# A change to a kernel

A Trainium2 kernel in raw Bass. Each change is traced through the code before it is run; then its result is given, and at the end why.

## The inputs

The reference program's inputs, by name, type and shape:

~~~text
L0_attn_x: float32 [1, 1024, 256]
L0_attn_Wq: float32 [16, 256, 16]
L0_attn_bq: float32 [16, 16]
L0_attn_Wk: float32 [16, 256, 16]
L0_attn_bk: float32 [16, 16]
L0_attn_Wv: float32 [16, 256, 16]
L0_attn_bv: float32 [16, 16]
L0_attn_Wo: float32 [256, 256]
L0_attn_bo: float32 [256]
L0_ffn_router_w: float32 [32, 256]
L0_ffn_router_b: float32 [32]
L0_ffn_gate_w: float32 [32, 192, 256]
L0_ffn_up_w: float32 [32, 192, 256]
L0_ffn_down_w: float32 [32, 256, 192]
L0_ffn_shared_gate_w: float32 [192, 256]
L0_ffn_shared_up_w: float32 [192, 256]
L0_ffn_shared_down_w: float32 [256, 192]
L1_attn_wq: float32 [256, 256]
L1_attn_wk: float32 [256, 256]
L1_attn_wv: float32 [256, 256]
L1_attn_wo: float32 [256, 256]
L1_ffn_w_norm: float32 [256]
L1_ffn_w_router: float32 [256, 32]
L1_ffn_w_gate: float32 [32, 256, 176]
L1_ffn_w_up: float32 [32, 256, 176]
L1_ffn_w_down: float32 [32, 176, 256]
L1_ffn_sw_gate: float32 [256, 704]
L1_ffn_sw_up: float32 [256, 704]
L1_ffn_sw_down: float32 [704, 256]
L1_ffn_w_shared_gate: float32 [256, 1]
~~~

## The kernel

This version passes the check below. Parts that the changes do not touch are left out, as marked.

~~~python
import numpy as np
import concourse.bass as bass
from concourse import mybir
from contextlib import ExitStack
F32 = mybir.dt.float32
BF16 = mybir.dt.bfloat16
I32 = mybir.dt.int32
U32 = mybir.dt.uint32
ALU = mybir.AluOpType
ACT = mybir.ActivationFunctionType
AX = mybir.AxisListType
P = 128
T = 1024
NT = T // P
D = 256
KD = D // P
H = 16
DH = D // H
HG = 4
NG = H // HG
CH = 512
NC = T // CH
TPC = CH // P
E = 32
K = 4
SCALE = DH ** -0.5
LN_EPS = 1e-5
RMS_EPS = 1e-6
BIG = 1.0e30
SKIP = float(1 << 20)
CAP = 128
PARTS = 3
Q_PARTS = ((0, 3, 0), (3, 3, 1), (6, 1, 2))
K_PARTS = ((0, 3), (3, 3), (6, 1))
NPROD = 7
KQ = NPROD * DH
NSH = 2
KX = KQ + NSH
ONES_AT = KQ // 32 * 32
INTER = (192, 176)
CHUNK = (96, 88)
SHARED = (192, 704)
TILES = (64, 32)
E0 = (0, TILES[0])
R0 = (0, TILES[0] // 4)
NR = (E, E + 1)
RING = 4
SLOTS_AT = D
GATES_AT = D + K
TOKEN_AT = D + 2 * K
W = TOKEN_AT + 1
def exp_steps():
    return [(c, b) for c in range(NC) for b in range(TPC * (c + 1))]
STEPS = exp_steps()
NSTEP = len(STEPS)
def max_units():
    units = []
    for i in range(NT):
        if i >= TPC:
            units += [(0, i, hh, 1, 0, CH) for hh in range(HG)]
        w = (i % TPC + 1) * P
        n = {1: 4, 2: 2, 3: 1, 4: 1}[w // P]
        units += [(1, i, hh, n, (i // TPC) * CH, w) for hh in range(0, HG, n)]
    return units
MAX_UNITS = max_units()
NMAX = len(MAX_UNITS)
RB = 3
PB = 3
# ... lines 69 to 89 left out
SCHEDULE = schedule()
UNITS = [x for x in SCHEDULE if x[0] in ("max", "rows", "turn")]
UNIT_NO = {x: n for n, x in enumerate(UNITS)}
EMPTIED = [sum(y[0] != "rows" for y in UNITS[:n + 1]) for n in range(len(UNITS))]
ROWS_DONE = [sum(y[0] == "rows" for y in UNITS[:n + 1]) for n in range(len(UNITS))]
DIAGONAL = [b >= TPC * c for c, b in STEPS]
def masked_steps(st):
    g, s = divmod(st, NSTEP)
    return g * sum(DIAGONAL) + sum(DIAGONAL[:s + 1])
class Chain:
    def __init__(self, eng, sem):
        self.eng, self.sem, self.n = eng, sem, 0
    def step(self, ins):
        self.n += 1
        ins.then_inc(self.sem, 1)
    def wait(self):
        self.eng.wait_ge(self.sem, self.n)
    def link(self, ins):
        self.step(ins)
        self.wait()
def build(nc, a, out):
    ctx = ExitStack()
    with ctx:
        sems = {}
        def S(name):
            if name not in sems:
                sems[name] = ctx.enter_context(nc.semaphore(name))
            return sems[name]
        def sb(name, shape, dt=F32):
            return ctx.enter_context(nc.sbuf_tensor(name, shape, dt))
        qk_parts = [nc.dram_tensor(f"qk_parts{L}", (2, PARTS, DH, H, T), BF16).ap() for L in range(2)]
        slot_rows = [nc.dram_tensor(f"slot_rows{L}", (TILES[L] * P, W), F32).ap() for L in range(2)]
        acc = [[nc.dram_tensor(f"acc{L}_{x}", (T + P, D), F32).ap() for x in range(2)] for L in range(2)]
# ... lines 123 to 129 left out
        before = sb("before", [P, P], BF16)
# ... lines 131 to 140 left out
        bias_v = sb("bias_v", [P, D])
        bias_o = sb("bias_o", [P, D])
        cos_t = sb("cos_t", [P, T])
        sin_t = sb("sin_t", [P, T])
        V = sb("V", [P, NT, H, 32])
        w_sgu = sb("w_sgu", [P, KD, 2 * SHARED[1]])
        w_sdn = sb("w_sdn", [P, 8, D])
        w_rt = sb("w_rt", [P, KD, E + 1])
        b_rt = sb("b_rt", [P, E])
        w_nm = sb("w_nm", [P, D])
        QA = sb("QA", [P, H, T], BF16)
        KA = sb("KA", [P, H, T], BF16)
        X = sb("X", [P, 10240])
# ... lines 154 to 165 left out
        KAf = KA[:, :, :].rearrange("p h t -> p (h t)").bitcast(F32)
        rows = X[:, 0:RING * W].rearrange("p (r n) -> p r n", r=RING)
        rowsT = X[:, 1088:1600].rearrange("p (r k n) -> p r k n", r=2, k=KD)
        eact = X[:, 1600:2112].rearrange("p (r n) -> p r n", r=2)
        esilu = X[:, 2112:2624].rearrange("p (r n) -> p r n", r=2)
        erows = X[:, 2624:3136].rearrange("p (r n) -> p r n", r=2)
        ssilu = X[:, 3072:4096].rearrange("p (r n) -> p r n", r=2)
        shout = X[:, 4096:6144].rearrange("p (t n) -> p t n", t=NT)
        sum_odd = X[:, 6144:8192].rearrange("p (t n) -> p t n", t=NT)
        onehot = X[:, 8192:9216].rearrange("p (t k e) -> p t k e", t=NT, k=K)
        prod = X[:, 9216:10240].rearrange("p (t k e) -> p t k e", t=NT, k=K)
        w_gu = KAf[:, 0:RING * 2 * KD * INTER[0]].rearrange("p (r n) -> p r n", r=RING)
        w_dn = KAf[:, RING * 768:RING * 768 + RING * 2 * D].rearrange("p (r n) -> p r n", r=RING)
        empty = sb("empty", [P, W])
        own_first = sb("own_first", [P, RING])
        pause = sb("pause", [P, RING])
        own = sb("own", [P, RING])
        mine = sb("mine", [P, RING, K])
        egate = sb("egate", [P, RING])
# ... lines 185 to 194 left out
        gate = sb("gate", [P, NT, K])
# ... lines 196 to 209 left out
        ps = ctx.enter_context(nc.psum_tensor("ps", [P, 8, CH], F32))
        block = ctx.enter_context(nc.Block())
        @block.sync
        def _(sp):
# ... lines 214 to 217 left out
            def attention_weights(L):
                sp.dma_start(w_qkv[:, :, :, :], a[f"qkv{L}"].rearrange("a (k p) n -> p a k n", p=P))\
                  .then_inc(S(f"w_qkv{L}"), 16)
            def output_weights(L):
                sp.dma_start(w_o[:, :, :], a[f"wo{L}"].rearrange("(k p) n -> p k n", p=P)).then_inc(S(f"w_o{L}"), 16)
            def row_of(dst, name, sem):
                n = dst.shape[1]
                sp.dma_start(dst[:, :], a[name].rearrange("(o n) -> o n", o=1).broadcast_to([P, n])).then_inc(sem, 16)
            def expert_constants(L):
                n = 2 * SHARED[L]
                sp.dma_start(w_rt[:, :, 0:NR[L]], a[f"router{L}"].rearrange("(k p) n -> p k n", p=P))\
                  .then_inc(S(f"w_router{L}"), 16)
                sp.dma_start(w_sgu[:, :, 0:n], a[f"sgu{L}"]).then_inc(S(f"w_shared{L}"), 16)
                sp.dma_start(w_sdn[0:CHUNK[L], 0:SHARED[L] // CHUNK[L], :],
                             a[f"sdn{L}"].rearrange("(c p) n -> p c n", p=CHUNK[L])).then_inc(S(f"w_shared{L}"), 16)
            def empty_slots(L, i):
                sp.dma_start(slot_rows[L][i * P:(i + 8) * P, :].rearrange("(t p) d -> p t d", p=P),
                             empty[:, :].rearrange("p (o d) -> p o d", o=1).broadcast_to([P, 8, W]))\
                  .then_inc(S(f"slots_empty{L}"), 16)
            def zero_sums(L):
                sp.dma_start(acc[L][0][T:T + P, :], empty[:, 0:D]).then_inc(S(f"acc_start{L}"), 16)
                sp.dma_start(acc[L][1].rearrange("(t p) d -> p t d", p=P),
                             empty[:, 0:D].rearrange("p (o d) -> p o d", o=1).broadcast_to([P, NT + 1, D]))\
                  .then_inc(S(f"acc_start{L}"), 16)
# ... lines 242 to 244 left out
            for L in range(2):
# ... lines 246 to 248 left out
                for m in range(KD):
# ... lines 250 to 255 left out
                    if m == 0:
                        sp.wait_ge(S("consts" if L == 0 else "k_ones1"), 1)
                    for g in range(2 * m, 2 * m + 2):
                        hs = slice(HG * g, HG * (g + 1))
# ... lines 260 to 282 left out
                        for i in range(16 * g, 16 * g + 16, 8):
                            empty_slots(0, i)
                        empty_slots(1, 8 * g)
                if L == 0:
                    zero_sums(0)
                    zero_sums(1)
                ng, nd = KD * 2 * INTER[L], 2 * D
                def weights_in(r, e):
                    sp.dma_start(w_gu[:, r, 0:ng], a[f"gu{L}"][bass.ds(e, 1)].rearrange("o p n -> (o p) n"))\
                      .then_inc(S(f"w_gu_{r}"), 16)
                    sp.dma_start(w_dn[0:CHUNK[L], r, 0:nd], a[f"dn{L}"][bass.ds(e, 1)].rearrange("o p n -> (o p) n"))\
                      .then_inc(S(f"w_dn_{r}"), 16)
                def experts_of(i):
                    if L == 1:
                        return [i + r for r in range(RING)]
                    return [sp.value_load(texp_i[0:1, bass.ds(i + r, 1)], min_val=0, max_val=E - 1)
                            for r in range(RING)]
                sp.wait_ge(S(f"attn_proj{L}"), NT)
# ... lines 301 to 306 left out
                with sp.Fori(RING, TILES[L] - RING + 1, RING) as i0:
                    for r, e in enumerate(experts_of(i0)):
                        sp.wait_ge(S("e_down"), E0[L] + i0 + (r - RING + 1))
                        weights_in(r, e)
                for x in range(2):
                    sp.wait_ge(S(f"added_{x}"), 16 * (E0[L] + TILES[L]) // 2)
                for n in range(NC):
                    for x, dst in enumerate((shout, sum_odd)):
# ... lines 315 to 325 left out
        def _(pool):
# ... lines 327 to 358 left out
            for L in range(2):
# ... lines 360 to 386 left out
                def add_rows(blk, r):
                    i = blk * RING + r
                    pool.wait_ge(S("e_sb"), E0[L] + i + 1)
                    pool.tensor_tensor(pause[:, r:r + 1], empty[:, 0:1], empty[:, 1:2], ALU.add).then_inc(S("e_seen"), 1)
                    pool.wait_ge(S(f"acc_start{L}"), 16 * 3)
                    pool.indirect_dma_start(
                        out=acc[L][r % 2], out_offset=bass.IndirectOffsetOnAxis(ap=token[:, r:r + 1], axis=0),
                        in_=erows[:, r % 2, :], in_offset=None,
                        compute_op=ALU.add).then_inc(S(f"added_{r % 2}"), 16)
# ... lines 396 to 401 left out
        def _(pe):
            pe.wait_ge(S("consts"), 1)
            def transposes(tag, src, ready):
                for n in range(NC):
                    pe.wait_ge(*ready[n])
                    for k in range(KD):
                        for i in range(TPC):
                            mm = pe.transpose(ps[:, KD * n + k, i * P:(i + 1) * P],
                                              src[:, TPC * n + i, k * P:(k + 1) * P], identf[:, :])
                        mm.then_inc(S(f"xTp_{tag}"), 1)
            for L in range(2):
# ... lines 413 to 513 left out
                    if i >= 4:
                        pe.wait_ge(S(f"ao_sb{L}"), i - 3)
                    for k in range(KD):
                        mm = pe.matmul(ps[:, 4 + i % 4, 0:D], xT[:, k, i * P:(i + 1) * P], w_o[:, k, :],
                                       start=(k == 0), stop=(k == KD - 1))
                    mm.then_inc(S(f"attn_proj{L}"), 1)
                C = CHUNK[L]
                transposes(f"f{L}", xn, [(S(f"xn_f{L}"), TPC * (n + 1)) for n in range(NC)])
                pe.wait_ge(S(f"w_router{L}"), 16)
                pe.wait_ge(S(f"xT_f{L}"), KD * NC)
                pe.wait_ge(S(f"ao_sb{L}"), NT)
                for i in range(NT):
                    for k in range(KD):
                        mm = pe.matmul(ps[:, 4, i * NR[L]:(i + 1) * NR[L]], xT[:, k, i * P:(i + 1) * P],
                                       w_rt[:, k, 0:NR[L]], start=(k == 0), stop=(k == KD - 1))
                mm.then_inc(S(f"logits_ps{L}"), 1)
                pe.wait_ge(S(f"w_shared{L}"), 32)
                nsc = SHARED[L] // C
                def shared_up(u):
                    n, j = divmod(u, nsc)
                    if u >= 2:
                        pe.wait_ge(S(f"s_act{L}"), u - 1)
                    for x in range(2):
                        col = x * SHARED[L] + j * C
                        for k in range(KD):
                            mm = pe.matmul(ps[0:C, 2 * (u % 2) + x, :], w_sgu[:, k, col:col + C],
                                           xT[:, k, n * CH:(n + 1) * CH], start=(k == 0), stop=(k == KD - 1))
                    mm.then_inc(S(f"s_gu{L}"), 1)
                shared_up(0)
                shared_up(1)
                pe.wait_ge(S(f"picked{L}"), 1)
                for i in range(NT):
                    for j in range(i + 1):
                        mm = pe.matmul(ps[:, 5, i * E:(i + 1) * E], (ones if j < i else before)[:, :],
                                       picked[:, j, :], start=(j == 0), stop=(j == i))
                for j in range(NT):
# ... lines 550 to 552 left out
                for u in range(2, nsc * NC):
                    shared_up(u)
                actv = acts[:, 0:nsc * T].rearrange("p (c t) -> p c t", c=nsc)
                for i in range(NT):
                    pe.wait_ge(S(f"s_act{L}"), nsc * (i // TPC + 1))
                    if i >= 2:
                        pe.wait_ge(S(f"sh_sb{L}"), i - 1)
                    for j in range(nsc):
                        mm = pe.matmul(ps[:, 6 + i % 2, 0:D], actv[0:C, j, i * P:(i + 1) * P],
                                       w_sdn[0:C, j, :], start=(j == 0), stop=(j == nsc - 1))
                    mm.then_inc(S(f"sh_down{L}"), 1)
                I2 = INTER[L]
                def e_transpose(blk, r, first):
                    i = blk * RING + r
                    pe.wait_ge(S(f"rows_{r}"), 16 * (R0[L] + blk + 1))
                    if not (first and r < 2):
                        pe.wait_ge(S("rowsT"), E0[L] + i - 1)
                    for k in range(KD):
                        mm = pe.transpose(ps[:, r % 2, k * P:(k + 1) * P], rows[:, r, k * P:(k + 1) * P], identf[:, :])
                    mm.then_inc(S("e_tr"), 1)
                def e_up(blk, r, first):
                    i = blk * RING + r
                    pe.wait_ge(S("rowsT"), E0[L] + i + 1)
                    pe.wait_ge(S(f"w_gu_{r}"), 16 * (R0[L] + blk + 1))
                    if not (first and r < 2):
                        pe.wait_ge(S("e_act"), E0[L] + i - 1)
                    for x in range(2):
                        for j in range(2):
                            for k in range(KD):
                                col = (k * 2 + x) * I2 + j * C
                                mm = pe.matmul(ps[0:C, 2 + r % 2, (2 * x + j) * P:(2 * x + j + 1) * P],
                                               w_gu[:, r, col:col + C], rowsT[:, r % 2, k, :],
                                               start=(k == 0), stop=(k == KD - 1))
                    mm.then_inc(S("e_up"), 1)
                def e_down(blk, r, first):
                    i = blk * RING + r
                    pe.wait_ge(S("e_act"), E0[L] + i + 1)
                    pe.wait_ge(S(f"w_dn_{r}"), 16 * (R0[L] + blk + 1))
                    if not (first and r < 2):
                        pe.wait_ge(S("e_sb"), E0[L] + i - 1)
                    for j in range(2):
                        mm = pe.matmul(ps[:, 4 + r % 2, 0:D], eact[0:C, r % 2, j * P:(j + 1) * P],
                                       w_dn[0:C, r, j * D:(j + 1) * D], start=(j == 0), stop=(j == 1))
                    mm.then_inc(S("e_down"), 1)
                def e_block(blk, first, last):
                    for r in range(RING):
                        if not (last and r == RING - 1):
                            e_transpose(blk + (r + 1) // RING, (r + 1) % RING, first and r + 1 < RING)
                        e_up(blk, r, first)
                        if not (first and r == 0):
                            e_down(blk + (-1 if r == 0 else 0), (r - 1) % RING, first)
                pe.wait_ge(S(f"logits_sb{L}"), 1)
                pe.wait_ge(S(f"dest_done{L}"), 1)
                pe.wait_ge(S(f"s_act{L}"), nsc * NC)
                pe.wait_ge(S(f"sh_sb{L}"), NT)
                e_transpose(0, 0, True)
# ... lines 609 to 614 left out
        def _(act):
            for L in range(2):
                def xT_copy(tag):
                    for n in range(NC):
                        for k in range(KD):
                            u = KD * n + k
                            act.wait_ge(S(f"xTp_{tag}"), u + 1)
                            nc.scalar.activation(xT[:, k, n * CH:(n + 1) * CH], ps[:, u, :], ACT.Copy)\
                              .then_inc(S(f"xT_{tag}"), 1)
                xT_copy(f"a{L}")
                if L == 0:
                    act.wait_ge(S("bias_qkv"), 32)
                if L == 1:
                    act.wait_ge(S("summed0"), NC)
                for m in range(KD):
                    for j in range(2):
                        for n in range(NC):
                            u = (m * 2 + j) * NC + n
                            act.wait_ge(S(f"qk_ps{L}"), u + 1)
                            dst = qkf[:, j, m, n * CH:(n + 1) * CH]
                            if L == 0:
# ... lines 636 to 639 left out
                    for part in range(2):
                        for j in range(2):
                            n = 2 * m + j
                            if part == 0 and L == 0:
                                act.wait_ge(S(f"qk_sb{L}"), (n + 1) * NC)
                            if part == 0 and L == 1:
                                act.wait_ge(S("roped"), n + 1)
                            if part == 1:
                                act.wait_ge(S(f"parts_r1_{L}"), n + 1)
                            nc.scalar.activation(parts[:, j, m, part, :], qkf[:, j, m, :], ACT.Copy)\
                              .then_inc(S(f"parts_p{part + 1}_{L}"), 1)
                act.wait_ge(S(f"parts_out{L}"), 16 * 2 * KD * PARTS)
                def exps(st, p):
                    c, b = STEPS[st % NSTEP]
                    off = max(0, b * P - c * CH)
                    act.wait_ge(S(f"sc{L}"), 2 * st + p + 1)
                    if p == 0 and st >= PB:
                        act.wait_ge(S(f"pv{L}"), st - PB + 1)
                    nc.scalar.activation(probs[:, st % PB, 2 * p:2 * p + 2, off:CH], ps[:, 4 + 2 * p:6 + 2 * p, off:CH],
                                         ACT.Exp, scale=SCALE).then_inc(S(f"exp{L}"), 1)
                def pv_copy(n):
                    g, c = divmod(n, NC)
                    act.wait_ge(S(f"pv{L}"), NSTEP * g + (TPC if c == 0 else NSTEP))
                    if n >= 2:
                        act.wait_ge(S(f"unit{L}"), UNIT_NO[("turn", n - 2)] + 1)
                    nc.scalar.activation(pv_sb[:, n % 2, :], ps[:, RB, :], ACT.Copy).then_inc(S(f"pv_sb{L}"), 1)
                for x in SCHEDULE:
                    if x[0] == "score":
                        exps(*x[1:])
                    elif x[0] == "rows":
                        _, g, c = x
                        act.wait_ge(S(f"unit{L}"), UNIT_NO[x] + 1)
                        if g >= 1:
                            act.wait_ge(S(f"max_rows{L}"), 16 * NSH * g)
                        nc.scalar.activation(mT[:, c * CH:(c + 1) * CH], ps[0:NSH * HG, UNIT_NO[x] % RB, :],
                                             ACT.Copy).then_inc(S(f"maxT{L}"), 1)
                    elif x[0] == "weigh":
                        g, s = divmod(x[1], NSTEP)
                        if s in (TPC - 1, NSTEP - 1):
                            pv_copy(NC * g + (s == NSTEP - 1))
                xT_copy(f"y{L}")
                xT_copy(f"f{L}")
                C = CHUNK[L]
                nsc = SHARED[L] // C
                act.wait_ge(S(f"less_top{L}"), 1)
                nc.scalar.activation(gate[:, :, :], gate[:, :, :], ACT.Exp).then_inc(S(f"gate_exp{L}"), 1)
                if L == 1:
                    nc.scalar.activation(gall[:, :, :], gall[:, :, :], ACT.Exp).then_inc(S(f"gate_exp{L}"), 1)
                    nc.scalar.activation(sgate[:, :], lg[:, :, E], ACT.Tanh, scale=0.5).then_inc(S("sgate"), 1)
                for u in range(nsc * NC):
                    act.wait_ge(S(f"s_gu{L}"), u + 1)
                    if u >= 2:
                        act.wait_ge(S(f"s_act{L}"), u - 1)
                    nc.scalar.activation(ssilu[0:C, u % 2, :], ps[0:C, 2 * (u % 2), :], ACT.Silu)\
                      .then_inc(S(f"s_silu{L}"), 1)
                if L == 0:
                    for i in range(NT):
                        act.wait_ge(S("sh_down0"), i + 1)
                        nc.scalar.activation(shout[:, i, :], ps[:, 6 + i % 2, 0:D], ACT.Copy).then_inc(S("sh_sb0"), 1)
                def e_tile(blk, r, first):
                    i = blk * RING + r
                    act.wait_ge(S("e_tr"), E0[L] + i + 1)
                    if not (first and r < 2):
                        act.wait_ge(S("e_up"), E0[L] + i - 1)
                    nc.scalar.activation(rowsT[:, r % 2, :, :].rearrange("p k n -> p (k n)"),
                                         ps[:, r % 2, 0:D], ACT.Copy).then_inc(S("rowsT"), 1)
                def e_silu(blk, r, first):
                    i = blk * RING + r
                    act.wait_ge(S("e_up"), E0[L] + i + 1)
                    if not (first and r < 2):
                        act.wait_ge(S("e_act"), E0[L] + i - 1)
                    nc.scalar.activation(esilu[0:C, r % 2, :], ps[0:C, 2 + r % 2, 0:2 * P], ACT.Silu)\
                      .then_inc(S("e_silu"), 1)
                def rows_in(blk, r):
                    act.dma_start(rows[:, r, :], slot_rows[L][bass.ds((blk * RING + r) * P, P), :])\
                       .then_inc(S(f"rows_{r}"), 16)
                def e_block(blk, first, last):
                    for r in range(RING):
                        if not (last and r == RING - 1):
                            e_tile(blk + (r + 1) // RING, (r + 1) % RING, first and r + 1 < RING)
                        e_silu(blk, r, first)
                        if not last:
                            act.wait_ge(S("e_tr"), E0[L] + blk * RING + r + 1)
                            act.wait_ge(S("e_pick"), 2 * (E0[L] + blk * RING + r) + 2)
                            rows_in(blk + 1, r)
                act.wait_ge(S(f"scattered{L}"), 16 * NT * K)
                if L == 0:
                    act.wait_ge(S("tile_expert"), 1)
                for r in range(RING):
                    rows_in(0, r)
# ... lines 730 to 735 left out
        def _(dve):
            ch = Chain(dve, S("dve_own"))
            v = nc.vector
            def inv_sqrt(dst, src, eps, t0, t1):
                y, half, sq = dst[:, t0:t1], rs_half[:, t0:t1], rs_sq[:, t0:t1]
                ch.link(v.tensor_scalar(half, src, eps, None, ALU.add))
                ch.link(v.tensor_scalar(y.bitcast(I32), half.bitcast(I32), -0.5, float(0x5F3759DF), ALU.mult, ALU.add))
                ch.link(v.tensor_scalar(half, half, -0.5, None, ALU.mult))
                for _ in range(3):
                    ch.link(v.tensor_tensor(sq, y, y, ALU.mult))
                    ch.link(v.tensor_tensor(sq, sq, half, ALU.mult))
                    ch.link(v.scalar_tensor_tensor(y, sq, 1.5, y, ALU.add, ALU.mult))
            def row_stats(src, tiles):
                t0, t1 = tiles[0], tiles[-1] + 1
                for i in tiles:
                    ch.step(v.bn_stats(stats[:, i, :], src[:, i, :]))
                ch.wait()
                for i in tiles:
                    ch.step(v.bn_aggr(mv[:, i, :], stats[:, i, :]))
                ch.wait()
                inv_sqrt(rstd, mv[:, t0:t1, 1], LN_EPS, t0, t1)
            def norm(dst, src, i):
                return v.tensor_scalar(dst[:, i, 0:D], src[:, i, :], mv[:, i, 0:1], rstd[:, i:i + 1],
                                       ALU.subtract, ALU.mult)
            halves = (list(range(0, TPC)), list(range(TPC, NT)))
            for L in range(2):
# ... lines 762 to 802 left out
                for x in UNITS:
# ... lines 804 to 807 left out
                    if x[0] == "max":
# ... lines 809 to 813 left out
                        if u == NMAX - 1:
# ... lines 815 to 818 left out
                            v.scalar_tensor_tensor(nb[:, :, 1, :], mx[:, 1, :, :], -1.0, nb[:, :, 0, :],
                                                   ALU.mult, ALU.subtract).then_inc(S(f"neg_max{L}"), 1)
                    else:
                        g, c = divmod(x[1], NC)
                        t = ps[:, n % RB, :].rearrange("p (i h d) -> p i h d", i=TPC, h=HG)
                        ch.link(v.reciprocal(rden[:, c, :, :], t[:, :, :, DH]))
                        v.tensor_tensor(
# ... lines 826 to 828 left out
                            rden[:, c, :, :].rearrange("p i (h o) -> p i h o", o=1).broadcast_to([P, TPC, HG, DH]),
                            ALU.mult).then_inc(S(f"unit_out{L}"), 1)
                if L == 0:
                    dve.wait_ge(S("bias_o"), 48)
                for tiles in halves:
# ... lines 834 to 852 left out
                    else:
# ... lines 854 to 866 left out
                        for i in tiles:
                            v.scalar_tensor_tensor(xn[:, i, 0:D], hb[:, i, :], msq[:, i:i + 1], w_nm[:, :],
                                                   ALU.mult, ALU.mult).then_inc(S(f"xn_f{L}"), 1)
                dve.wait_ge(S(f"logits_ps{L}"), 1)
                lps = ps[:, 4, 0:NT * NR[L]].rearrange("p (t e) -> p t e", t=NT)
# ... lines 872 to 874 left out
                else:
                    ins = v.tensor_copy(lg[:, :, :], lps)
                ins.then_inc(S(f"logits_sb{L}"), 1)
                dve.wait_ge(S(f"logits_sb{L}"), 1)
                for i in range(NT):
# ... lines 880 to 892 left out
                if L == 1:
# ... lines 894 to 896 left out
                    ch.wait()
                ins.then_inc(S(f"less_top{L}"), 1)
                dve.wait_ge(S(f"ranks{L}"), 1)
                rank = ps[:, 5, 0:NT * E].rearrange("p (t e) -> p t e", t=NT)
# ... lines 901 to 943 left out
                    m3 = tmap.rearrange("p (i e) -> p i e", i=TILES[0])
                    ch.link(v.tensor_tensor(
                        m3, iota_t[:, :].rearrange("p (i o) -> p i o", o=1).broadcast_to([1, TILES[0], E]),
                        tend[0:1, :].rearrange("p (o e) -> p o e", o=1).broadcast_to([1, TILES[0], E]), ALU.is_ge))
                    ch.link(v.tensor_reduce(texp, m3, AX.X, ALU.add))
                    v.tensor_scalar(texp_i[:, :], texp, float(E - 1), None, ALU.min).then_inc(S("tile_expert"), 1)
                C = CHUNK[L]
                nsc = SHARED[L] // C
                actv = acts[:, 0:nsc * T].rearrange("p (c t) -> p c t", c=nsc)
                for u in range(nsc * NC):
                    n, j = divmod(u, nsc)
                    dve.wait_ge(S(f"s_silu{L}"), u + 1)
                    v.tensor_tensor(actv[0:C, j, n * CH:(n + 1) * CH], ps[0:C, 2 * (u % 2) + 1, :],
                                    ssilu[0:C, u % 2, :], ALU.mult).then_inc(S(f"s_act{L}"), 1)
                if L == 1:
                    for i in range(NT):
                        dve.wait_ge(S("sh_down1"), i + 1)
                        v.scalar_tensor_tensor(shout[:, i, :], ps[:, 6 + i % 2, 0:D], sgate[:, i:i + 1], hb[:, i, :],
                                               ALU.mult, ALU.add).then_inc(S("sh_sb1"), 1)
                def e_pick(blk, r, first):
                    i = blk * RING + r
                    dve.wait_ge(S(f"rows_{r}"), 16 * (R0[L] + blk + 1))
                    if not (first and L == 0):
                        dve.wait_ge(S(f"added_{r % 2}"), 16 * (E0[L] // 2 + 2 * blk + r // 2 - 1))
                        dve.wait_ge(S("e_seen"), E0[L] + i - RING + 1)
                    v.scalar_tensor_tensor(mine[:, r, :], rows[:, r, SLOTS_AT:GATES_AT], own[:, r:r + 1],
                                           rows[:, r, GATES_AT:TOKEN_AT], ALU.is_equal, ALU.mult).then_inc(S("e_pick"), 1)
                    v.tensor_copy(token[:, r:r + 1], rows[:, r, TOKEN_AT:W].bitcast(I32)).then_inc(S("e_pick"), 1)
                def e_gate(blk, r):
                    i = blk * RING + r
                    dve.wait_ge(S("e_pick"), 2 * (E0[L] + i) + 2)
                    v.tensor_reduce(egate[:, r:r + 1], mine[:, r, :], AX.X, ALU.add).then_inc(S("e_gate"), 1)
                def e_mult(blk, r, first):
                    i = blk * RING + r
                    dve.wait_ge(S("e_silu"), E0[L] + i + 1)
                    if not (first and r < 2):
                        dve.wait_ge(S("e_down"), E0[L] + i - 1)
                    v.tensor_tensor(eact[0:C, r % 2, :], ps[0:C, 2 + r % 2, 2 * P:4 * P], esilu[0:C, r % 2, :],
                                    ALU.mult).then_inc(S("e_act"), 1)
                def e_out(blk, r, first):
                    i = blk * RING + r
                    dve.wait_ge(S("e_down"), E0[L] + i + 1)
                    dve.wait_ge(S("e_gate"), E0[L] + i + 1)
                    if not (first and r < 2 and L == 0):
                        dve.wait_ge(S(f"added_{r % 2}"), 16 * (E0[L] // 2 + 2 * blk + r // 2))
                    v.tensor_scalar(erows[:, r % 2, :], ps[:, 4 + r % 2, 0:D], egate[:, r:r + 1], None, ALU.mult)\
                     .then_inc(S("e_sb"), 1)
                def e_block(blk, first, last):
                    for r in range(RING):
                        e_pick(blk, r, first)
                        e_mult(blk, r, first)
                        e_gate(blk, r)
                        if not (first and r == 0):
                            e_out(blk + (-1 if r == 0 else 0), (r - 1) % RING, first)
                    if not last:
                        v.tensor_scalar(own[:, :], own[:, :], float(RING * P), None, ALU.add).then_inc(S("own"), 1)
                        dve.wait_ge(S("own"), L * (TILES[0] // RING - 1) + blk + 1)
# ... lines 1001 to 1006 left out
                for n, tiles in enumerate(halves):
# ... lines 1008 to 1016 left out
                    for i in tiles:
# ... lines 1018 to 1020 left out
                        else:
                            ins.then_inc(S("final"), 1)
                    if L == 0:
                        ch.wait()
def kernel(**inputs):
# ... lines 1026 to 1034 left out
    d["bqk"] = np.stack([g[f"L0_attn_{n}"].reshape(KD, P) for n in ("bq", "bk")]).transpose(2, 0, 1)
    d["bv"] = g["L0_attn_bv"].reshape(D)
    d["bo"] = g["L0_attn_bo"]
    d["router_b"] = g["L0_ffn_router_b"]
    d["w_norm"] = g["L1_ffn_w_norm"]
    d["router0"] = g["L0_ffn_router_w"].T
    d["router1"] = np.concatenate([g["L1_ffn_w_router"], g["L1_ffn_w_shared_gate"]], axis=1)
    def up(gate, upw):
        both = np.stack([gate, upw], axis=-2)
        s = both.shape
        both = both.reshape(s[:-3] + (KD, P) + s[-2:])
        n = both.ndim
        return both.transpose(tuple(range(n - 4)) + (n - 3, n - 4, n - 2, n - 1))
    def down(w, c):
        return w.reshape(E, -1, c, D).transpose(0, 2, 1, 3).reshape(E, c, -1)
    d["gu0"] = up(g["L0_ffn_gate_w"].transpose(0, 2, 1), g["L0_ffn_up_w"].transpose(0, 2, 1)).reshape(E, P, -1)
    d["gu1"] = up(g["L1_ffn_w_gate"], g["L1_ffn_w_up"]).reshape(E, P, -1)
    d["dn0"] = down(g["L0_ffn_down_w"].transpose(0, 2, 1), CHUNK[0])
    d["dn1"] = down(g["L1_ffn_w_down"], CHUNK[1])
    d["sgu0"] = up(g["L0_ffn_shared_gate_w"].T, g["L0_ffn_shared_up_w"].T).reshape(P, KD, -1)
    d["sgu1"] = up(g["L1_ffn_sw_gate"], g["L1_ffn_sw_up"]).reshape(P, KD, -1)
    d["sdn0"] = g["L0_ffn_shared_down_w"].T
    d["sdn1"] = g["L1_ffn_sw_down"]
    pos = np.arange(T, dtype=np.float32)[:, None]
    inv = (np.float32(10000.0) ** (-(np.arange(0, DH, 2, dtype=np.float32) / np.float32(DH)))).astype(np.float32)
    ang = np.repeat(pos * inv, 2, axis=1)
    sign = np.where(np.arange(DH) % 2 == 0, -1.0, 1.0).astype(np.float32)
    d["cos"] = np.tile(np.cos(ang).T, (P // DH, 1)).astype(np.float32)
    d["sin"] = np.tile((np.sin(ang) * sign).T, (P // DH, 1)).astype(np.float32)
    nc = bacc.Bacc("TRN2", target_bir_lowering=False, num_devices=1)
    arrays, args = {}, {}
    for name, x in d.items():
        x = np.ascontiguousarray(x)
        arrays[f"in_{name}"] = x
        args[name] = nc.dram_tensor(f"in_{name}", x.shape, mybir.dt.from_np(x.dtype), kind="ExternalInput").ap()
    out = nc.dram_tensor("out_x", (T, D), F32, kind="ExternalOutput").ap()
# ... lines 1071 to 1074 left out
~~~

## The check

Each version is built for the chip and then run in the instruction-level simulator with its race detector on. The run must end, and the outputs must be finite and agree with the reference within bounds. A version can fail by a data race, a semaphore race, a deadlock, NaN or inf, wrong values, a read of memory that it has not written, or a refusal by the build. The simulator fills memory that was never written with NaN and refuses most reads of bytes that still belong to an earlier tile.

## Change 1, to the kernel above

~~~diff
--- before.py
+++ after.py
@@ -38,8 +38,12 @@
 KX = KQ + NSH
 ONES_AT = KQ // 32 * 32
 INTER = (192, 176)
-CHUNK = (96, 88)
 SHARED = (192, 704)
+HALF = P // 2
+FULL = 1
+SFULL = tuple(w // P for w in SHARED)
+UPC = 2 * FULL + 1
+EW = KD * UPC * P + D
 TILES = (64, 32)
 E0 = (0, TILES[0])
 R0 = (0, TILES[0] // 4)
@@ -144,7 +148,7 @@
         sin_t = sb("sin_t", [P, T])
         V = sb("V", [P, NT, H, 32])
         w_sgu = sb("w_sgu", [P, KD, 2 * SHARED[1]])
-        w_sdn = sb("w_sdn", [P, 8, D])
+        w_sdn = sb("w_sdn", [P, SFULL[1] + 1, D])
         w_rt = sb("w_rt", [P, KD, E + 1])
         b_rt = sb("b_rt", [P, E])
         w_nm = sb("w_nm", [P, D])
@@ -174,8 +178,8 @@
         sum_odd = X[:, 6144:8192].rearrange("p (t n) -> p t n", t=NT)
         onehot = X[:, 8192:9216].rearrange("p (t k e) -> p t k e", t=NT, k=K)
         prod = X[:, 9216:10240].rearrange("p (t k e) -> p t k e", t=NT, k=K)
-        w_gu = KAf[:, 0:RING * 2 * KD * INTER[0]].rearrange("p (r n) -> p r n", r=RING)
-        w_dn = KAf[:, RING * 768:RING * 768 + RING * 2 * D].rearrange("p (r n) -> p r n", r=RING)
+        w_ex = KAf[:, 0:RING * EW].rearrange("p (r n) -> p r n", r=RING)
+        w_rest = KAf[:, RING * EW:RING * (EW + D)].rearrange("p (r n) -> p r n", r=RING)
         empty = sb("empty", [P, W])
         own_first = sb("own_first", [P, RING])
         pause = sb("pause", [P, RING])
@@ -224,12 +228,14 @@
                 n = dst.shape[1]
                 sp.dma_start(dst[:, :], a[name].rearrange("(o n) -> o n", o=1).broadcast_to([P, n])).then_inc(sem, 16)
             def expert_constants(L):
-                n = 2 * SHARED[L]
+                n, f = (2 * SFULL[L] + 1) * P, SFULL[L]
                 sp.dma_start(w_rt[:, :, 0:NR[L]], a[f"router{L}"].rearrange("(k p) n -> p k n", p=P))\
                   .then_inc(S(f"w_router{L}"), 16)
                 sp.dma_start(w_sgu[:, :, 0:n], a[f"sgu{L}"]).then_inc(S(f"w_shared{L}"), 16)
-                sp.dma_start(w_sdn[0:CHUNK[L], 0:SHARED[L] // CHUNK[L], :],
-                             a[f"sdn{L}"].rearrange("(c p) n -> p c n", p=CHUNK[L])).then_inc(S(f"w_shared{L}"), 16)
+                sp.dma_start(w_sdn[:, 0:f, :], a[f"sdn{L}"][0:f * P, :].rearrange("(c p) n -> p c n", p=P))\
+                  .then_inc(S(f"w_shared{L}"), 16)
+                sp.dma_start(w_sdn[0:SHARED[L] - f * P, f, :], a[f"sdn{L}"][f * P:SHARED[L], :])\
+                  .then_inc(S(f"w_shared{L}"), 16)
             def empty_slots(L, i):
                 sp.dma_start(slot_rows[L][i * P:(i + 8) * P, :].rearrange("(t p) d -> p t d", p=P),
                              empty[:, :].rearrange("p (o d) -> p o d", o=1).broadcast_to([P, 8, W]))\
@@ -286,12 +292,12 @@
                 if L == 0:
                     zero_sums(0)
                     zero_sums(1)
-                ng, nd = KD * 2 * INTER[L], 2 * D
+                rest = INTER[L] - P
                 def weights_in(r, e):
-                    sp.dma_start(w_gu[:, r, 0:ng], a[f"gu{L}"][bass.ds(e, 1)].rearrange("o p n -> (o p) n"))\
-                      .then_inc(S(f"w_gu_{r}"), 16)
-                    sp.dma_start(w_dn[0:CHUNK[L], r, 0:nd], a[f"dn{L}"][bass.ds(e, 1)].rearrange("o p n -> (o p) n"))\
-                      .then_inc(S(f"w_dn_{r}"), 16)
+                    sp.dma_start(w_ex[:, r, :], a[f"ex{L}"][bass.ds(e, 1)].rearrange("o p n -> (o p) n"))\
+                      .then_inc(S(f"w_ex_{r}"), 16)
+                    sp.dma_start(w_rest[0:rest, r, :], a[f"dn{L}"][bass.ds(e, 1)].rearrange("o p n -> (o p) n"))\
+                      .then_inc(S(f"w_rest_{r}"), 16)
                 def experts_of(i):
                     if L == 1:
                         return [i + r for r in range(RING)]
@@ -517,7 +523,6 @@
                         mm = pe.matmul(ps[:, 4 + i % 4, 0:D], xT[:, k, i * P:(i + 1) * P], w_o[:, k, :],
                                        start=(k == 0), stop=(k == KD - 1))
                     mm.then_inc(S(f"attn_proj{L}"), 1)
-                C = CHUNK[L]
                 transposes(f"f{L}", xn, [(S(f"xn_f{L}"), TPC * (n + 1)) for n in range(NC)])
                 pe.wait_ge(S(f"w_router{L}"), 16)
                 pe.wait_ge(S(f"xT_f{L}"), KD * NC)
@@ -527,16 +532,17 @@
                         mm = pe.matmul(ps[:, 4, i * NR[L]:(i + 1) * NR[L]], xT[:, k, i * P:(i + 1) * P],
                                        w_rt[:, k, 0:NR[L]], start=(k == 0), stop=(k == KD - 1))
                 mm.then_inc(S(f"logits_ps{L}"), 1)
-                pe.wait_ge(S(f"w_shared{L}"), 32)
-                nsc = SHARED[L] // C
+                pe.wait_ge(S(f"w_shared{L}"), 48)
+                srest, erest = SHARED[L] - SFULL[L] * P, INTER[L] - P
+                nsc = SFULL[L] + 1
                 def shared_up(u):
                     n, j = divmod(u, nsc)
                     if u >= 2:
                         pe.wait_ge(S(f"s_act{L}"), u - 1)
-                    for x in range(2):
-                        col = x * SHARED[L] + j * C
+                    for x in range(2 if j < SFULL[L] else 1):
+                        col = (x * SFULL[L] + j if j < SFULL[L] else 2 * SFULL[L]) * P
                         for k in range(KD):
-                            mm = pe.matmul(ps[0:C, 2 * (u % 2) + x, :], w_sgu[:, k, col:col + C],
+                            mm = pe.matmul(ps[:, 2 * (u % 2) + x, :], w_sgu[:, k, col:col + P],
                                            xT[:, k, n * CH:(n + 1) * CH], start=(k == 0), stop=(k == KD - 1))
                     mm.then_inc(S(f"s_gu{L}"), 1)
                 shared_up(0)
@@ -558,10 +564,10 @@
                     if i >= 2:
                         pe.wait_ge(S(f"sh_sb{L}"), i - 1)
                     for j in range(nsc):
-                        mm = pe.matmul(ps[:, 6 + i % 2, 0:D], actv[0:C, j, i * P:(i + 1) * P],
-                                       w_sdn[0:C, j, :], start=(j == 0), stop=(j == nsc - 1))
+                        rows_j = P if j < SFULL[L] else srest
+                        mm = pe.matmul(ps[:, 6 + i % 2, 0:D], actv[0:rows_j, j, i * P:(i + 1) * P],
+                                       w_sdn[0:rows_j, j, :], start=(j == 0), stop=(j == nsc - 1))
                     mm.then_inc(S(f"sh_down{L}"), 1)
-                I2 = INTER[L]
                 def e_transpose(blk, r, first):
                     i = blk * RING + r
                     pe.wait_ge(S(f"rows_{r}"), 16 * (R0[L] + blk + 1))
@@ -573,26 +579,25 @@
                 def e_up(blk, r, first):
                     i = blk * RING + r
                     pe.wait_ge(S("rowsT"), E0[L] + i + 1)
-                    pe.wait_ge(S(f"w_gu_{r}"), 16 * (R0[L] + blk + 1))
+                    pe.wait_ge(S(f"w_ex_{r}"), 16 * (R0[L] + blk + 1))
                     if not (first and r < 2):
-                        pe.wait_ge(S("e_act"), E0[L] + i - 1)
-                    for x in range(2):
-                        for j in range(2):
-                            for k in range(KD):
-                                col = (k * 2 + x) * I2 + j * C
-                                mm = pe.matmul(ps[0:C, 2 + r % 2, (2 * x + j) * P:(2 * x + j + 1) * P],
-                                               w_gu[:, r, col:col + C], rowsT[:, r % 2, k, :],
-                                               start=(k == 0), stop=(k == KD - 1))
+                        pe.wait_ge(S("e_act"), 2 * (E0[L] + i - 1))
+                    for m in range(UPC):
+                        for k in range(KD):
+                            col = (k * UPC + m) * P
+                            mm = pe.matmul(ps[:, 2 + r % 2, m * P:(m + 1) * P], w_ex[:, r, col:col + P],
+                                           rowsT[:, r % 2, k, :], start=(k == 0), stop=(k == KD - 1))
                     mm.then_inc(S("e_up"), 1)
                 def e_down(blk, r, first):
                     i = blk * RING + r
-                    pe.wait_ge(S("e_act"), E0[L] + i + 1)
-                    pe.wait_ge(S(f"w_dn_{r}"), 16 * (R0[L] + blk + 1))
+                    pe.wait_ge(S("e_act"), 2 * (E0[L] + i) + 2)
+                    pe.wait_ge(S(f"w_rest_{r}"), 16 * (R0[L] + blk + 1))
                     if not (first and r < 2):
                         pe.wait_ge(S("e_sb"), E0[L] + i - 1)
-                    for j in range(2):
-                        mm = pe.matmul(ps[:, 4 + r % 2, 0:D], eact[0:C, r % 2, j * P:(j + 1) * P],
-                                       w_dn[0:C, r, j * D:(j + 1) * D], start=(j == 0), stop=(j == 1))
+                    pe.matmul(ps[:, 4 + r % 2, 0:D], eact[:, r % 2, 0:P], w_ex[:, r, KD * UPC * P:EW],
+                              start=True, stop=False)
+                    mm = pe.matmul(ps[:, 4 + r % 2, 0:D], eact[0:erest, r % 2, P:2 * P], w_rest[0:erest, r, :],
+                                   start=False, stop=True)
                     mm.then_inc(S("e_down"), 1)
                 def e_block(blk, first, last):
                     for r in range(RING):
@@ -679,8 +684,8 @@
                             pv_copy(NC * g + (s == NSTEP - 1))
                 xT_copy(f"y{L}")
                 xT_copy(f"f{L}")
-                C = CHUNK[L]
-                nsc = SHARED[L] // C
+                srest, erest = SHARED[L] - SFULL[L] * P, INTER[L] - P
+                nsc = SFULL[L] + 1
                 act.wait_ge(S(f"less_top{L}"), 1)
                 nc.scalar.activation(gate[:, :, :], gate[:, :, :], ACT.Exp).then_inc(S(f"gate_exp{L}"), 1)
                 if L == 1:
@@ -690,8 +695,12 @@
                     act.wait_ge(S(f"s_gu{L}"), u + 1)
                     if u >= 2:
                         act.wait_ge(S(f"s_act{L}"), u - 1)
-                    nc.scalar.activation(ssilu[0:C, u % 2, :], ps[0:C, 2 * (u % 2), :], ACT.Silu)\
-                      .then_inc(S(f"s_silu{L}"), 1)
+                    if u % nsc < SFULL[L]:
+                        ins = nc.scalar.activation(ssilu[:, u % 2, :], ps[:, 2 * (u % 2), :], ACT.Silu)
+                    else:
+                        ins = nc.scalar.activation(ssilu[HALF:HALF + srest, u % 2, :], ps[0:srest, 2 * (u % 2), :],
+                                                   ACT.Silu)
+                    ins.then_inc(S(f"s_silu{L}"), 1)
                 if L == 0:
                     for i in range(NT):
                         act.wait_ge(S("sh_down0"), i + 1)
@@ -707,9 +716,10 @@
                     i = blk * RING + r
                     act.wait_ge(S("e_up"), E0[L] + i + 1)
                     if not (first and r < 2):
-                        act.wait_ge(S("e_act"), E0[L] + i - 1)
-                    nc.scalar.activation(esilu[0:C, r % 2, :], ps[0:C, 2 + r % 2, 0:2 * P], ACT.Silu)\
-                      .then_inc(S("e_silu"), 1)
+                        act.wait_ge(S("e_act"), 2 * (E0[L] + i - 1))
+                    nc.scalar.activation(esilu[:, r % 2, 0:P], ps[:, 2 + r % 2, 0:P], ACT.Silu).then_inc(S("e_silu"), 1)
+                    nc.scalar.activation(esilu[HALF:HALF + erest, r % 2, P:2 * P], ps[0:erest, 2 + r % 2, 2 * P:3 * P],
+                                         ACT.Silu).then_inc(S("e_silu"), 1)
                 def rows_in(blk, r):
                     act.dma_start(rows[:, r, :], slot_rows[L][bass.ds((blk * RING + r) * P, P), :])\
                        .then_inc(S(f"rows_{r}"), 16)
@@ -947,14 +957,20 @@
                         tend[0:1, :].rearrange("p (o e) -> p o e", o=1).broadcast_to([1, TILES[0], E]), ALU.is_ge))
                     ch.link(v.tensor_reduce(texp, m3, AX.X, ALU.add))
                     v.tensor_scalar(texp_i[:, :], texp, float(E - 1), None, ALU.min).then_inc(S("tile_expert"), 1)
-                C = CHUNK[L]
-                nsc = SHARED[L] // C
+                srest, erest = SHARED[L] - SFULL[L] * P, INTER[L] - P
+                nsc = SFULL[L] + 1
                 actv = acts[:, 0:nsc * T].rearrange("p (c t) -> p c t", c=nsc)
                 for u in range(nsc * NC):
                     n, j = divmod(u, nsc)
                     dve.wait_ge(S(f"s_silu{L}"), u + 1)
-                    v.tensor_tensor(actv[0:C, j, n * CH:(n + 1) * CH], ps[0:C, 2 * (u % 2) + 1, :],
-                                    ssilu[0:C, u % 2, :], ALU.mult).then_inc(S(f"s_act{L}"), 1)
+                    if j < SFULL[L]:
+                        ins = v.tensor_tensor(actv[:, j, n * CH:(n + 1) * CH], ps[:, 2 * (u % 2) + 1, :],
+                                              ssilu[:, u % 2, :], ALU.mult)
+                    else:
+                        up = slice(HALF, HALF + srest)
+                        ins = v.tensor_tensor(actv[0:srest, j, n * CH:(n + 1) * CH], ps[up, 2 * (u % 2), :],
+                                              ssilu[up, u % 2, :], ALU.mult)
+                    ins.then_inc(S(f"s_act{L}"), 1)
                 if L == 1:
                     for i in range(NT):
                         dve.wait_ge(S("sh_down1"), i + 1)
@@ -975,11 +991,14 @@
                     v.tensor_reduce(egate[:, r:r + 1], mine[:, r, :], AX.X, ALU.add).then_inc(S("e_gate"), 1)
                 def e_mult(blk, r, first):
                     i = blk * RING + r
-                    dve.wait_ge(S("e_silu"), E0[L] + i + 1)
+                    dve.wait_ge(S("e_silu"), 2 * (E0[L] + i) + 2)
                     if not (first and r < 2):
                         dve.wait_ge(S("e_down"), E0[L] + i - 1)
-                    v.tensor_tensor(eact[0:C, r % 2, :], ps[0:C, 2 + r % 2, 2 * P:4 * P], esilu[0:C, r % 2, :],
-                                    ALU.mult).then_inc(S("e_act"), 1)
+                    v.tensor_tensor(eact[:, r % 2, 0:P], ps[:, 2 + r % 2, P:2 * P], esilu[:, r % 2, 0:P], ALU.mult)\
+                     .then_inc(S("e_act"), 1)
+                    up = slice(HALF, HALF + erest)
+                    v.tensor_tensor(eact[0:erest, r % 2, P:2 * P], ps[up, 2 + r % 2, 2 * P:3 * P],
+                                    esilu[up, r % 2, P:2 * P], ALU.mult).then_inc(S("e_act"), 1)
                 def e_out(blk, r, first):
                     i = blk * RING + r
                     dve.wait_ge(S("e_down"), E0[L] + i + 1)
@@ -1040,19 +1059,20 @@
     d["router0"] = g["L0_ffn_router_w"].T
     d["router1"] = np.concatenate([g["L1_ffn_w_router"], g["L1_ffn_w_shared_gate"]], axis=1)
     def up(gate, upw):
-        both = np.stack([gate, upw], axis=-2)
-        s = both.shape
-        both = both.reshape(s[:-3] + (KD, P) + s[-2:])
-        n = both.ndim
-        return both.transpose(tuple(range(n - 4)) + (n - 3, n - 4, n - 2, n - 1))
-    def down(w, c):
-        return w.reshape(E, -1, c, D).transpose(0, 2, 1, 3).reshape(E, c, -1)
-    d["gu0"] = up(g["L0_ffn_gate_w"].transpose(0, 2, 1), g["L0_ffn_up_w"].transpose(0, 2, 1)).reshape(E, P, -1)
-    d["gu1"] = up(g["L1_ffn_w_gate"], g["L1_ffn_w_up"]).reshape(E, P, -1)
-    d["dn0"] = down(g["L0_ffn_down_w"].transpose(0, 2, 1), CHUNK[0])
-    d["dn1"] = down(g["L1_ffn_w_down"], CHUNK[1])
-    d["sgu0"] = up(g["L0_ffn_shared_gate_w"].T, g["L0_ffn_shared_up_w"].T).reshape(P, KD, -1)
-    d["sgu1"] = up(g["L1_ffn_sw_gate"], g["L1_ffn_sw_up"]).reshape(P, KD, -1)
+        n = gate.shape[-1] // P * P
+        fill = [(0, 0)] * (gate.ndim - 1) + [(0, HALF - (gate.shape[-1] - n))]
+        both = np.concatenate([gate[..., :n], upw[..., :n], np.pad(gate[..., n:], fill), np.pad(upw[..., n:], fill)],
+                              axis=-1)
+        return np.swapaxes(both.reshape(both.shape[:-2] + (KD, P, both.shape[-1])), -3, -2)
+    def expert(gate, upw, down):
+        return np.concatenate([up(gate, upw).reshape(E, P, -1), down[:, :P]], axis=-1)
+    down0 = g["L0_ffn_down_w"].transpose(0, 2, 1)
+    d["ex0"] = expert(g["L0_ffn_gate_w"].transpose(0, 2, 1), g["L0_ffn_up_w"].transpose(0, 2, 1), down0)
+    d["ex1"] = expert(g["L1_ffn_w_gate"], g["L1_ffn_w_up"], g["L1_ffn_w_down"])
+    d["dn0"] = down0[:, P:]
+    d["dn1"] = g["L1_ffn_w_down"][:, P:]
+    d["sgu0"] = up(g["L0_ffn_shared_gate_w"].T, g["L0_ffn_shared_up_w"].T)
+    d["sgu1"] = up(g["L1_ffn_sw_gate"], g["L1_ffn_sw_up"])
     d["sdn0"] = g["L0_ffn_shared_down_w"].T
     d["sdn1"] = g["L1_ffn_sw_down"]
     pos = np.arange(T, dtype=np.float32)[:, None]
~~~

### Trace

1. Hunks in order.
   - Constants: `CHUNK` goes; `HALF`=64, `FULL`=1, `SFULL`=(1, 5), `UPC`=3 and `EW`=2·3·128+256=1024 arrive.
   - `w_sdn` goes from 8 to 6 blocks.
   - `w_gu`/`w_dn` become `w_ex`/`w_rest` inside `KAf`.
   - SP: the shared down weights take two DMAs (three on `w_shared{L}`). Expert weights use semaphores `w_ex_{r}`, `w_rest_{r}`.
   - PE: `w_shared` wait 48; `shared_up` in 128-wide blocks, the last one holding gate and up together; shared down, `e_up`, `e_down` recut.
   - ACT: shared and expert SiLU, the remainder written to partitions 64 and up; two `e_silu` increments per tile.
   - DVE: matching multiplies; two `e_act` increments per tile.
   - Host: `up`, `expert`, `ex*`, `dn*`, `sgu*`.

2. Space. `KAf` has 16·1024 bf16 = 8192 fp32 columns. `w_ex` is 0:4096 and `w_rest` is 4096:5120. The old pair was 0:3072 and 3072:5120, so the end is the same. New in extent are partitions 96–127 of columns 3072:4096; the old `w_gu` already took all 128 partitions below that, and `KA` was dead by the same waits. `w_sdn` shrinks by 2 KiB per partition. `w_sgu` needs (2·5+1)·128=1408 columns and has 2·704=1408.

3. Do the host layouts match the column arithmetic? For the experts, `both` is gate[:128], up[:128], gate rest padded to 64, up rest padded to 64: 384 columns. Reshape to (E, KD, P, 384), swap to (E, P, KD, 384), flatten to 768, and append `down[:, :P]` (E, 128, 256): 1024 = `EW`. In `e_up`, `col = (k * UPC + m) * P`, so k=1, m=2 gives 640:768, the remainder of the second half of D. `w_ex[:, r, KD * UPC * P:EW]` is 768:1024, the down rows 0–127. For layer 1, INTER=176 leaves 48, padded by 16, so up starts at column 64 of that block. For the shared weights in layer 1: gate 0:640, up 640:1280, rest 1280:1408; `(x*5+j)*P` and `2*5*P` select exactly these. Layouts agree.

4. DMA shapes. `a["dn0"]` is (32, 64, 256) into `w_rest[0:64, r, :]`; `dn1` gives 48 rows. `sdn1[0:640]` becomes 5 blocks, and rows 640:704 go to `w_sdn[0:64, 5, :]`. Layer 0: one block, then rows 128:192 to block 1. Three DMAs of 16 make the waited 48, the full count, which the Trainium skill's DMA page requires before data counts as landed.

5. Shared units, banks and values. Layer 0: nsc=2, four units. u=0 (j=0) writes banks 0 and 1; u=1 (j=1, remainder) writes only bank 2, both halves: gate in partitions 0–63, up in 64–127. u=2 waits `s_act` ≥ 1 and u=3 waits ≥ 2, each the multiply of the unit two back. Layer 1: nsc=6, units 0–11; u=5 and u=11 are remainders, in bank 2. ACT reads `ps[0:srest, 2 * (u % 2), :]` and DVE reads `ps[up, 2 * (u % 2), :]`, the same bank. Can they collide? `dve.wait_ge(S(f"s_silu{L}"), u + 1)` puts DVE after ACT. PE is kept out by `s_act`. ACT's next unit uses another bank. `ssilu` slot reuse waits `s_act` ≥ u-1.

6. Legality of the partition moves. ACT reads PSUM from partition 0 and writes SBUF from 64; DVE reads PSUM and SBUF both from 64 and writes from 0. Starts are whole quadrants and each access is 64 or 48 partitions, ending at 128 or 112. Each operand carries its own start address, as the Trainium skill's SBUF page describes. The multiply has one PSUM input and one SBUF input, so the single-PSUM-input limit holds and the two-SBUF-input quadrant hazard does not arise. All writes are fp32 to SBUF.

7. Is every remainder byte written before it is read? `ssilu[64:128]` is written by ACT in the same unit. `actv[0:64, j]` is written by DVE and read by PE as `actv[0:rows_j, ...]` with `rows_j`=64. `w_sdn[0:64, f]` has its DMA. Shared down waits `nsc * (i // TPC + 1)`: for layer 1, tile 0 waits 6 and tile 4 waits 12, all units of that half. `actv` now spans 2·1024 or 6·1024 columns, against 2·1024 or 8·1024.

8. Expert semaphores. `e_act` counts 2 per tile. Tile 0, layer 0: `e_down` waits 2. Tile 2 (r=2): `e_up` and `e_silu` wait 2·(0+2-1)=2, tile 0 finished. Middle tile 30: 58 = tiles 0–29 wholly done minus one, i.e. 29 tiles through tile 28, which held the same slot. Layer 1 tile 0: `e_down` waits 2·64+2=130, since layer 0 ended at 128. Last tile 31: 2·95+2=192, the final total. `e_silu`: `2 * (E0[L] + i) + 2`, 2 for tile 0 and 192 for the last. Every printed wait on either name was rescaled, and each name has one incrementing engine. The block epilogues are left out; they call on the same helper functions or are unseen, so nothing is claimed of them.

9. Expert buffers. `e_up` writes bank 2+r%2, columns 0:384. ACT reads 0:128 and `ps[0:erest, ..., 256:384]`; DVE reads 128:256 and partitions 64 upward of 256:384, only after both SiLU increments. Both `eact` pieces are written before either `e_down` matmul, by the even count waited. `eact` reuse: `e_down` ≥ E0+i-1. `esilu` reuse: both multiplies of tile i-2. No pair is left unordered.

10. PSUM accumulation. In `e_up` the m groups run one after another, and each finishes k=0, 1 before the next `start`. PSUM rules say a later first matmul clears bits, not data, so finished columns stay. `e_down`: `start=True, stop=False` over K=128, then `start=False, stop=True` over K=64 or 48, same output 128 partitions × 256 columns, consecutive in PE order. Could the two row extents count as different concurrent row tiles? The second uses rows 0–63, inside the first's full array, and is not a disjoint tile; TensorE matmuls complete in program order. The shared down chain has the same form.

11. Weight lifetime. `w_ex` now also feeds `e_down`. `e_down` waits only `w_rest_{r}`; was `w_ex_{r}` met? `e_up` of the same tile precedes it on PE and waits `w_ex_{r}` ≥ 16(R0+blk+1). The refill in `Fori`: i0=4, r=0 waits `e_down` ≥ 1, tile 0's last reader; i0=60, r=3 waits ≥ 60, tile 59, the former holder of slot 3. Overwrite follows the last read.

12. Removed names. No printed line still uses `CHUNK`, `C`, `I2`, `w_gu` or `w_dn`. `up` is a local slice on DVE and a host function in `kernel`, in separate scopes.

13. Weighing. No fault emerged. The riskiest new access is DVE's read of `esilu[up, r % 2, P:2 * P]` beside `ps[up, ...]` in the bank ACT also reads; `dve.wait_ge(S("e_silu"), 2 * (E0[L] + i) + 2)` closes it. Remaining doubt lies in left-out lines that might name an old constant. The forecast is a pass.

Verdict before the run: it passes the check (chance of passing: 88 in 100).

### Result

The version passed the check.

## Why change 1 passed

A near version failed with a data race:

~~~text
PsumBankConflict: PSUM bank conflict (core 0): DVE READ(ps) and the earlier Activation READ(ps) both use PSUM bank 2, partitions 0-31, and nothing orders them: the earlier instruction is Activation instruction #161 and engine DVE is only synchronized with Activation instructions through #160.
Prior Instruction I-4775 : ACT Activation out=[dt.float32@X_set+657600:[[10240, 64], [1, 128]]] in=[dt.float32@ps_set+1280:[[4096, 64], [1, 128]], 0, 1, 0] func=ActivationFunctionType.Silu  update:S[e_silu]++1
[cut]
~~~

From that version to this one:

~~~diff
--- before.py
+++ after.py
@@ -992,10 +992,9 @@
                 def e_mult(blk, r, first):
                     i = blk * RING + r
-                    dve.wait_ge(S("e_silu"), 2 * (E0[L] + i) + 1)
+                    dve.wait_ge(S("e_silu"), 2 * (E0[L] + i) + 2)
                     if not (first and r < 2):
                         dve.wait_ge(S("e_down"), E0[L] + i - 1)
                     v.tensor_tensor(eact[:, r % 2, 0:P], ps[:, 2 + r % 2, P:2 * P], esilu[:, r % 2, 0:P], ALU.mult)\
                      .then_inc(S("e_act"), 1)
-                    dve.wait_ge(S("e_silu"), 2 * (E0[L] + i) + 2)
                     up = slice(HALF, HALF + erest)
                     v.tensor_tensor(eact[0:erest, r % 2, P:2 * P], ps[up, 2 + r % 2, 2 * P:3 * P],
~~~

The easiest place to break is the expert multiply in `e_mult`. For one tile, ACT runs two SiLU reads of bank `2 + r % 2`: columns 0:128 on all partitions, then `ps[0:erest, 2 + r % 2, 2 * P:3 * P]`. DVE's first multiply reads columns 128:256 of the same bank on all partitions. The columns are disjoint, yet bank and quadrant coincide.

The near version waited only for `2 * (E0[L] + i) + 1`, the first SiLU, before that multiply. Its message names the Activation at `ps_set+1280`, which is 2·512+256: bank 2, column 256, 64 partitions. That is the second SiLU. It says DVE was synchronized only through Activation #160 while this one is #161. The DVE instruction is cut from the message; it is likely the first multiply, and the reported partitions 0-31 fit.

`dve.wait_ge(S("e_silu"), 2 * (E0[L] + i) + 2)` now stands before both multiplies, so both reads by ACT have finished. In the other direction, `e_up` waits for `2 * (E0[L] + i - 1)` on `e_act`, and ACT's next SiLU uses the other bank.

The rule comes from the message and the Trainium skill's PSUM page: two engines may not access one bank and quadrant at once, reads included, even at disjoint columns.

On a chip. No chip run of this version is shown, and a pass in the simulator leaves that open.

The trace in hindsight. Step 9 decided it ("only after both SiLU increments"), with the counts of step 8; step 13 named the right wait but tied it to the second multiply, which the near version also guarded with that line; what the near version lacked was that wait before the first multiply. Step 6 is false in "each access is 64 or 48 partitions, ending at 128 or 112": only the accesses that start at 64 end there, while those that start at 0 end at 64 or 48. Its legality finding stands.

Step 6's "All writes are fp32 to SBUF" rests partly on a left-out line, since the declaration of `acts` is not printed. Step 8 left the block epilogues open, and step 13 left open whether unseen lines name an old constant; the pass settles both for the build and the simulator. No second fault was named.

To carry over. When one engine's work on a PSUM bank is split into two instructions, check that another engine's first access to the same bank and quadrant waits for both, even where the columns it reads are already finished.
